# Start-up sequence ahead of the main loop: order of the tensor-engine and vector-engine work for the first batch

A Trainium2 kernel in raw Bass, reviewed for correctness before it was run.

## The reference

~~~python
import numpy as np
import jax
import jax.numpy as jnp
def _softmax(x, axis=-1):
    return jax.nn.softmax(x, axis=axis)
def _gelu(x):
    return jax.nn.gelu(x, approximate=True)
def _silu(x):
    return jax.nn.silu(x)
def _sigmoid(x):
    return jax.nn.sigmoid(x)
def _layernorm(x, axis=-1, eps=1e-05):
    m = jnp.mean(x, axis=axis, keepdims=True)
    v = jnp.var(x, axis=axis, keepdims=True)
    return (x - m) / jnp.sqrt(v + eps)
def _scatter_add(tgt, idx, src, axis=0):
    return tgt.at[idx].add(src)
def _segment_sum(src, seg, n):
    return jax.ops.segment_sum(src, seg, n)
kernel_name = 'mk_seq_preln_d1_jaxref_r8_ad2240'
def setup_inputs(seed: int=0):
    np.random.seed(seed)
    _w = jnp.asarray
    def _L0_attn_setup():
        import jax, jax.numpy as jnp
        import numpy as np
        B, S, D, H, R = (2, 256, 128, 16, 64)
        HD = D // H
        VOCAB = 2 * R + 1
        key = jax.random.key(seed)
        ks = jax.random.split(key, 7)
        s = 0.02
        return {'x': jax.random.normal(ks[0], (B, S, D), jnp.float32), 'W_qkv': jax.random.normal(ks[1], (D, 3 * D), jnp.float32) * s, 'b_qkv': jnp.zeros((3 * D,), jnp.float32), 'W_out': jax.random.normal(ks[2], (D, D), jnp.float32) * s, 'b_out': jnp.zeros((D,), jnp.float32), 'rel_emb_k': jax.random.normal(ks[3], (VOCAB, HD), jnp.float32) * s, 'rel_emb_v': jax.random.normal(ks[4], (VOCAB, HD), jnp.float32) * s}
    _L0_attn_in = _L0_attn_setup()
    def _L0_ffn_setup():
        import jax, jax.numpy as jnp
        import numpy as np
        NUM_EXPERTS = 8
        TOP_K = 2
        key = jax.random.key(seed)
        ks = jax.random.split(key, 5)
        B, L, E, H, N = (2, 256, 128, 256, NUM_EXPERTS)
        return {'x': jax.random.normal(ks[0], (B, L, E), dtype=jnp.float32), 'gate_kernel': jax.random.normal(ks[1], (E, N), dtype=jnp.float32) / np.sqrt(E), 'w0_kernel': jax.random.normal(ks[2], (N, E, H), dtype=jnp.float32) / np.sqrt(E), 'w1_kernel': jax.random.normal(ks[3], (N, E, H), dtype=jnp.float32) / np.sqrt(E), 'wo_kernel': jax.random.normal(ks[4], (N, H, E), dtype=jnp.float32) / np.sqrt(H)}
    _L0_ffn_in = _L0_ffn_setup()
    _d = {'L0_attn_x': _L0_attn_in['x'], 'L0_attn_W_qkv': _L0_attn_in['W_qkv'], 'L0_attn_b_qkv': _L0_attn_in['b_qkv'], 'L0_attn_W_out': _L0_attn_in['W_out'], 'L0_attn_b_out': _L0_attn_in['b_out'], 'L0_attn_rel_emb_k': _L0_attn_in['rel_emb_k'], 'L0_attn_rel_emb_v': _L0_attn_in['rel_emb_v'], 'L0_ffn_gate_kernel': _L0_ffn_in['gate_kernel'], 'L0_ffn_w0_kernel': _L0_ffn_in['w0_kernel'], 'L0_ffn_w1_kernel': _L0_ffn_in['w1_kernel'], 'L0_ffn_wo_kernel': _L0_ffn_in['wo_kernel']}
    _x0 = _d['L0_attn_x']
    _d['L0_attn_x'] = jax.random.normal(jax.random.fold_in(jax.random.key(seed), 1), (32, 256, 128), dtype=_x0.dtype)
    del _x0
    return _d
def reference(L0_attn_x, L0_attn_W_qkv, L0_attn_b_qkv, L0_attn_W_out, L0_attn_b_out, L0_attn_rel_emb_k, L0_attn_rel_emb_v, L0_ffn_gate_kernel, L0_ffn_w0_kernel, L0_ffn_w1_kernel, L0_ffn_wo_kernel):
    def _L0_attn_ref(x, W_qkv, b_qkv, W_out, b_out, rel_emb_k, rel_emb_v):
        import jax, jax.numpy as jnp
        import numpy as np
        B, S, D, H, R = (2, 256, 128, 16, 64)
        HD = D // H
        VOCAB = 2 * R + 1
        b, s, d = x.shape
        hd = d // H
        idx = jnp.arange(s)
        dist = jnp.clip(idx[None, :] - idx[:, None], -R, R) + R
        pe_k = rel_emb_k[dist]
        pe_v = rel_emb_v[dist]
        qkv = (x @ W_qkv + b_qkv).reshape(b, s, 3, H, hd)
        qkv = jnp.transpose(qkv, (2, 0, 3, 1, 4))
        q, k, v = (qkv[0], qkv[1], qkv[2])
        q = q / jnp.sqrt(jnp.asarray(hd, x.dtype))
        score = jnp.einsum('bhqd,bhkd->bhqk', q, k) + jnp.einsum('bhqd,qkd->bhqk', q, pe_k)
        attn = jax.nn.softmax(score, axis=-1)
        ctx = jnp.einsum('bhqk,bhkd->bhqd', attn, v) + jnp.einsum('bhqk,qkd->bhqd', attn, pe_v)
        ctx = jnp.transpose(ctx, (0, 2, 1, 3)).reshape(b, s, d)
        return ctx @ W_out + b_out
    def _L0_ffn_ref(x, gate_kernel, w0_kernel, w1_kernel, wo_kernel):
        import jax, jax.numpy as jnp
        import numpy as np
        NUM_EXPERTS = 8
        TOP_K = 2
        B, L, E = x.shape
        gate_logits = jnp.einsum('ble,en->bln', x, gate_kernel)
        top_k_weights, top_k_indices = jax.lax.top_k(gate_logits, TOP_K)
        softmax_probs = jax.nn.softmax(top_k_weights.astype(jnp.float32), axis=-1)
        weights = jnp.zeros_like(gate_logits)
        b_idx = jnp.arange(B)[:, None, None]
        l_idx = jnp.arange(L)[:, None]
        weights = weights.at[b_idx, l_idx, top_k_indices].set(softmax_probs)
        layer_w0 = jnp.einsum('ble,neh->blnh', x, w0_kernel)
        layer_w1 = jnp.einsum('ble,neh->blnh', x, w1_kernel)
        layer_mult = jax.nn.silu(layer_w0) * layer_w1
        intermediate = jnp.einsum('blnh,nhe->blne', layer_mult, wo_kernel)
        output = jnp.einsum('blne,bln->ble', intermediate, weights)
        return output
    x = L0_attn_x
    x = x + _L0_attn_ref(_layernorm(x, axis=-1), L0_attn_W_qkv, L0_attn_b_qkv, L0_attn_W_out, L0_attn_b_out, L0_attn_rel_emb_k, L0_attn_rel_emb_v)
    x = x + _L0_ffn_ref(_layernorm(x, axis=-1), L0_ffn_gate_kernel, L0_ffn_w0_kernel, L0_ffn_w1_kernel, L0_ffn_wo_kernel)
    return x
_drawn_inputs = setup_inputs
def setup_inputs(seed=0):
    import zlib
    import numpy as np
    out = dict(_drawn_inputs(seed))
    spreads = {'L0_attn_b_qkv': (0.0, 0.1), 'L0_attn_b_out': (0.0, 0.1)}
    factors = {'L0_attn_W_qkv': 4.046, 'L0_attn_rel_emb_k': 32.378, 'L0_attn_rel_emb_v': 4.447}
    for name, (base, spread) in spreads.items():
        noise = np.random.default_rng([zlib.crc32(name.encode()), seed]).standard_normal(out[name].shape)
        drawn = base * np.exp(spread * noise) if base else spread * noise
        out[name] = jnp.asarray(drawn.astype(out[name].dtype))
    for name, factor in factors.items():
        out[name] = (out[name] * factor).astype(out[name].dtype)
    return out
~~~

## The kernel before

This version passed the check below.

Parts that the change does not touch are left out, as marked.

~~~python
from contextlib import ExitStack
import numpy as np
import concourse.bass as bass
from concourse import mybir
from concourse.alu_op_type import AluOpType as ALU
F32 = mybir.dt.float32
F32R = mybir.dt.float32r
U32 = mybir.dt.uint32
ACT = mybir.ActivationFunctionType
AX = mybir.AxisListType
P = 128
NB, S, D = 32, 256, 128
H, HD = 16, 8
R = 64
NC = S // P
UH = 8
HU = 4
NU = NB * H // UH
NE, HID = 8, 256
NM = HID // P
BT = 512
NK = NB * S // BT
WIN = R + P
PITCH = WIN + P
VS = 32
EPS = 1e-5
BIG = 3.0e38
def counted(eng, reg, count):
# ... lines 29 to 31 left out
    return reg
class Num:
    def __init__(self, v, i):
        self.v, self.i = v, i
    def __mul__(self, k):
        return Num(self.v * k, self.i * k)
    def __add__(self, k):
        return Num(self.v + k, self.i + k)
    def __sub__(self, k):
        return self + (-k)
def layer_program(nc, x, w_qkv, w_out, gate, w0, w1, wo, bqk, bv, bout, ek_win, ek_ref, ev_rows, ev_edge,
                  ident_in, sel_in, pick_in, iota_in, mask_in, out):
    ctx = ExitStack()
    with ctx:
        def sb(name, shape, dt=F32):
            return ctx.enter_context(nc.sbuf_tensor(name, shape, dt))
        def bank(name):
            return ctx.enter_context(nc.psum_tensor(name, [P, 512], F32))
        def sem(name):
            return ctx.enter_context(nc.semaphore(name))
# ... lines 52 to 84 left out
        val = sb("val", [P, 2, NC, H, VS])
        lrow = sb("lrow", [P, 2, NC, HU, WIN])
        bias = sb("bias", [P, NC, UH, S])
        sneg = sb("sneg", [P, 2, NC, S])
# ... lines 89 to 134 left out
        lscr = nc.dram_tensor("lscr", [2, NC, P, HU, PITCH], F32, kind="Internal").ap()
        pscr = nc.dram_tensor("pscr", [2, NC, P, HU, PITCH], F32, kind="Internal").ap()
        x1d = nc.dram_tensor("x1d", [NB * S, D], F32, kind="Internal").ap()
        CST, IST = P * HU * PITCH, HU * PITCH
        def by_key(half, c):
            return bass.AP(lscr.tensor, (half * NC + c) * CST + P - 1, [[IST - 1, P], [PITCH, HU], [1, WIN]])
        def by_offset(half, c):
            return bass.AP(pscr.tensor, (half * NC + c) * CST + c, [[IST + 1, P], [PITCH, HU], [1, WIN]])
        x_v = x.rearrange("(b c p) d -> b p c d", c=NC, p=P)
        x1_v = x1d.rearrange("(b c p) d -> b p c d", c=NC, p=P)
# ... lines 145 to 187 left out
        LOOP = (4, 15)
        LAST = NK + 2
        def iterations(eng, body):
            for i in range(LOOP[0]):
                body(Num(i, i))
            with eng.Fori(*LOOP) as t:
                body(Num(t, LOOP[0] + 1))
            for i in range(LOOP[1], LAST + 1):
                body(Num(i, i))
        block = ctx.enter_context(nc.Block())
        @block.sync
        def _(sp):
# ... lines 200 to 217 left out
            def store_l(u, half):
                ready0 = counted(sp, counts[0], u * UH + HU * (half + 1))
                if u.i >= 1:
                    ready1 = counted(sp, counts[1], u * 32)
# ... lines 222 to 227 left out
            def load_bias(u, half):
# ... lines 229 to 233 left out
                if u.i >= 1:
                    sp.wait_ge(s_ttr, ready1)
                heads = slice(HU * half, HU * half + HU)
                for c in range(NC):
                    sp.dma_start(bias[:, c, heads, R * c:R * c + WIN], by_key(half, c)).then_inc(s_br[half], 16)
            def store_p(u, half, par):
# ... lines 240 to 244 left out
                if u.i >= 1:
                    sp.wait_ge(s_pr[half], ready1)
                heads = slice(HU * half, HU * half + HU)
                for c, at in ((0, P - 1), (1, 0)):
                    sp.dma_start(pscr[half, c, :, :, at:at + WIN],
                                 prob[:, par, c, heads, R * c:R * c + WIN]).then_inc(s_pw[half], 16)
            def load_prel(u, half):
                ready0 = counted(sp, counts[0], u * 32 + 32)
                if u.i >= 1:
                    ready1 = counted(sp, counts[1], (u - 1) * UH + HU * (half + 1))
                    ready2 = counted(sp, counts[2], (u - 1) * 4 + 2 * (half + 1))
                sp.wait_ge(s_margin, 16 * 8)
                sp.wait_ge(s_pw[half], ready0)
                if u.i >= 1:
                    sp.wait_ge(s_rt_ps, ready1)
                    sp.wait_ge(s_tail, ready2)
                heads = slice(HU * half, HU * half + HU)
                for c in range(NC):
                    sp.dma_start(prel[:, c, heads, :], by_offset(half, c)).then_inc(s_pr[half], 16)
            for half in range(2):
                store_l(Num(0, 0), half)
                load_bias(Num(0, 0), half)
            def body(t):
                for s in range(4):
# ... lines 269 to 330 left out
        def _(gp_):
# ... lines 332 to 345 left out
            gp_.wait_ge(s_mh, 1)
            spread(Num(0, 0))
            spread(Num(1, 1))
            gp_.wait_ge(s_boot, 1)
            def body(t):
# ... lines 351 to 408 left out
        def _(pe):
# ... lines 410 to 422 left out
            def project(b):
# ... lines 424 to 428 left out
                lx[0] = [(s_qk32, b * 2 + 2)]
            def stack(b, g):
                lx_free()
                pe.wait_ge(s_hi, (b + 1).v)
# ... lines 433 to 436 left out
                              start=False, stop=True)
                last.then_inc(s_stk_ps, 1)
                lx[0] = [(s_stk, b * 4 + g + 1)]
            def values(b):
                lx_free()
                for c in range(NC):
                    last = mm(LX[:, D * c:D * c + D], xnT[:, P * c:P * c + P], wqkv_sb[:, 2 * D:3 * D],
                              start=True, stop=True)
                last.then_inc(s_v_ps, 1)
                lx[0] = [(s_v, b + 1)]
            def rel_logits(u, par, half, n):
                g, j = 2 * half + n // 4, n % 4
                lx_free()
                if n % 4 == 0:
                    pe.wait_ge(s_stk, (u * 2 + n // 4 + 1).v)
                rows = slice(32 * j, 32 * j + 32)
                for c in range(NC):
                    last = mm(LX[:, WIN * c:WIN * c + WIN], qk[rows, par, g, 0, P * c:P * c + P], ek[rows, c, :],
                              start=True, stop=True)
                last.then_inc(s_l_ps, 1)
                lx[0] = [(s_l, u * UH + n + 1)]
            def scores(u, par, half, n):
                g, j = 2 * half + n // 4, n % 4
                if u.i > 0 or n > 0:
                    pe.wait_ge(s_ttr, (u * 16 + 2 * n).v)
                rows = slice(32 * j, 32 * j + 32)
                for c in range(NC):
                    last = mm(SB_[:, S * c:S * c + S], qk[rows, par, g, 0, P * c:P * c + P], qk[rows, par, g, 1, :],
                              start=True, stop=True)
                last.then_inc(s_s, 1)
            def transposes(u, upar, n):
                if n < 2:
                    pe.wait_ge(s_exp, (u * 16 + 14 + 2 * n).v)
                if u.i > 0 or n > 0:
                    pe.wait_ge(s_pt, (u * UH + n).v)
                for kc in range(NC):
                    for c in range(NC):
                        last = tr(PT[:, S * kc + P * c:S * kc + P * c + P], prob[:, upar, c, n, P * kc:P * kc + P],
                                  ident[:, :])
                last.then_inc(s_pt_ps, 1)
            def band_transposes(u, n, spread):
                if u.i > 0 or n > 0:
                    pe.wait_ge(s_rt, (u * UH + n).v)
                if spread is not None and spread.i > 0:
                    pe.wait_ge(s_we, spread.v)
                if n % 4 == 0:
                    pe.wait_ge(s_pr[n // 4], (u * 32 + 32).v)
                for c, at in ((0, R), (1, 0)):
                    last = tr(RT[:, P * c:P * c + P], prel[:, c, n, at:at + P], ident[:, :])
                last.then_inc(s_rt_ps, 1)
            def context(u, batches, par, half, n):
                if n == 0:
                    pe.wait_ge(s_v, batches.v)
                    if u.i > 0:
                        pe.wait_ge(s_cT, (u * 1).v)
                pe.wait_ge(s_pt, (u * UH + n + 2).v)
                pe.wait_ge(s_rt, (u * UH + n + 2).v)
                for kc in range(NC):
                    for m in (n, n + 1):
                        mm(o_of(m), val[:, par, kc, UH * half + m, :], pT[:, m % 2, kc, :], start=(kc == 0), stop=False)
                for c in range(NC):
                    for m in (n, n + 1):
                        last = mm(o_of(m)[:, P * c:P * c + P], ev[:, c, :], rT[:, m % 2, P * c:P * c + P],
                                  start=False, stop=(c == 1))
                        if c == 1:
                            last.then_inc(s_pv, 1)
            def o_of(m):
                return PV[32 * (m % 4):32 * (m % 4) + 32, S * (m // 4):S * (m // 4) + S]
            def hidden(o, i, e, m):
                cols = slice(P * m, P * m + P)
                mm(o[:, :], w01_hi[:, i, e, cols], xw_hi[:, :], start=True, stop=False)
                mm(o[:, :], w01_hi[:, i, e, cols], xw_lo[:, :], start=False, stop=False)
                return mm(o[:, :], w01_lo[:, i, e, cols], xw_hi[:, :], start=False, stop=True)
            def hidden_half(k, q):
                if 0 <= k.i < NK:
                    p, e, m = q // 2, q // 4, (q // 2) % 2
                    kp = k * (NE * NM) + p
                    if q % 2 == 0:
                        if p == 0:
                            pe.wait_ge(s_xw_hi, (k + 1).v)
                            pe.wait_ge(s_xw_lo, (k + 1).v)
                            if k.i == 0:
                                pe.wait_ge(s_part, 4)
                                pe.wait_ge(s_const2, 16 * 4)
                        if kp.i > 0:
                            pe.wait_ge(s_ag, (kp * 1).v)
                        hidden(H0, 0, e, m).then_inc(s_h0, 1)
                    else:
                        if kp.i > 0:
                            pe.wait_ge(s_ug, (kp * 1).v)
                        hidden(H1, 1, e, m).then_inc(s_h1, 1)
            pe.wait_ge(s_const, 16 * 12)
            rows_T(Num(0, 0))
            project(Num(0, 0))
            pe.wait_ge(s_boot, 1)
            for g in range(4):
                stack(Num(0, 0), g)
            values(Num(0, 0))
            for n in range(UH):
                rel_logits(Num(0, 0), 0, 0, n)
            def body(t):
                lx[0] = [(s_l, t * 32 + 8 if t.i < NK else Num(NU * UH, NU * UH))]
                if 0 <= (t * 2 - 2).i < NB:
                    lx[0].append((s_cnT, t * 2 - 1))
                rt_spread = (t - 2) * NE + 1 if 0 <= (t - 2).i < NK else None
                for s in range(4):
                    u = t * 4 + s
                    half = s % 2
                    for n in range(UH):
                        q = s * UH + n
                        v = u - 1
                        batches = t * 2 + (s + 1) // 2
                        if 0 <= v.i < NU:
                            transposes(v, (s + 1) % 2, n)
                        if q == 31:
                            hidden_half(t - 2, q)
                        if u.i + 1 < NU:
                            rel_logits(u + 1, ((s + 1) // 2) % 2, (s + 1) % 2, n)
                        if u.i < NU:
                            scores(u, (s // 2) % 2, half, n)
                        if 0 <= v.i < NU:
                            band_transposes(v, n, rt_spread)
                            rt_spread = None
                        k = t - 2
                        if q < 31:
                            hidden_half(k, q)
                        if s % 2 == 0:
                            b = t * 2 + s // 2 + 1
                            if b.i < NB:
                                if n == 1:
                                    rows_T(b)
                                if n == 3:
                                    project(b)
                                if n in (5, 6):
                                    stack(b, n - 5)
                        else:
                            b = t * 2 + (s - 1) // 2 + 1
                            if b.i < NB:
                                if n in (0, 1):
                                    stack(b, n + 2)
                                if n == 2:
                                    values(b)
                        if s % 2 == 1:
                            pb = t * 2 + (s - 3) // 2
                            if 0 <= pb.i < NB:
                                if n in (3, 4):
                                    c = n - 3
                                    lx_free()
                                    pe.wait_ge(s_cT, (pb * 2 + 2).v)
                                    for g in range(4):
                                        last = tr(LX[:, P * g:P * g + P], cT[:, g, P * c:P * c + P], ident[:, :])
                                    last.then_inc(s_cx_ps, 1)
                                    lx[0] = [(s_t2, pb * 2 + c + 1)]
                                if n == 6:
                                    lx_free()
                                    pe.wait_ge(s_cn, (pb * 2 + 2).v)
                                    for c in range(NC):
                                        last = tr(LX[:, P * c:P * c + P], cn[:, c, :], ident[:, :])
                                    last.then_inc(s_cnT_ps, 1)
                                    lx[0] = [(s_cnT, pb + 1)]
                            pb = t * 2 + (s - 1) // 2 - 2
                            if n == 5 and 0 <= pb.i < NB:
                                lx_free()
                                pe.wait_ge(s_wl, (pb + 1).v)
                                for c in range(NC):
                                    last = tr(LX[0:2 * NE, P * c:P * c + P], wr[:, c, :].bitcast(F32), ident[:, :])
                                last.then_inc(s_ws_ps, 1)
                                lx[0] = [(s_ws, pb + 1)]
                        else:
                            pb = t * 2 + s // 2 - 2
                            if 0 <= pb.i < NB:
                                if n == 0:
                                    lx_free()
                                    if pb.i == 0:
                                        pe.wait_ge(s_const2, 16 * 4)
                                    pe.wait_ge(s_cnT, (pb + 1).v)
                                    for c in range(NC):
                                        last = mm(LX[:, P * c:P * c + P], cnT[:, P * c:P * c + P], wout_sb[:, :],
                                                  start=True, stop=True)
                                    last.then_inc(s_op_ps, 1)
                                    lx[0] = [(s_x1, pb + 1)]
                                if n == 2:
                                    lx_free()
                                    pe.wait_ge(s_xn2, (pb * 2 + 2).v)
                                    for c in range(NC):
                                        last = tr(LX[:, P * c:P * c + P], xn2[:, c, :], ident[:, :])
                                    last.then_inc(s_xs_ps, 1)
                                    lx[0] = [(s_xs, pb + 1)]
                                if n == 4:
                                    lx_free()
                                    pe.wait_ge(s_xs, (pb + 1).v)
                                    o = BT // 2 * ((s // 2) % 2)
                                    for c in range(NC):
                                        last = mm(LX[:, NE * c:NE * c + NE], xs[:, o + P * c:o + P * c + P],
                                                  gate_sb[:, :], start=True, stop=True)
# ... lines 632 to 663 left out
        def _(act):
# ... lines 665 to 677 left out
            def take_stack(b, par, g):
                act.wait_ge(s_stk_ps, (b * 4 + g + 1).v)
                f(qk[:, par, g, :, :], LX[:, :].rearrange("p (w s) -> p w s", w=2), ACT.Copy).then_inc(s_stk, 1)
            take_xnT(Num(0, 0))
            hi_parts(Num(0, 0))
            act.wait_ge(s_boot, 1)
            for g in range(4):
                take_stack(Num(0, 0), 0, g)
            def body(t):
                for s in range(4):
# ... lines 688 to 743 left out
                            par = (s // 2 + 1) % 2
                            if b.i < NB:
                                if n == 1:
                                    take_xnT(b)
                                if n == 5:
                                    take_stack(b, par, 0)
                            pb = t * 2 + s // 2 - 2
                            if 0 <= pb.i < NB:
                                o = BT // 2 * ((s // 2) % 2)
                                if n == 2:
                                    act.wait_ge(s_xs_ps, (pb + 1).v)
                                    if pb.i >= 2:
                                        act.wait_ge(s_xw_hi, ((t - 2) + 1).v)
                                        act.wait_ge(s_xw_lo, ((t - 2) + 1).v)
                                    f(xs[:, o:o + S], LX[:, 0:S], ACT.Copy).then_inc(s_xs, 1)
                                if n == 6:
                                    act.wait_ge(s_gd, (pb + 1).v)
                                    f(ge[:, :], gd[:, :], ACT.Exp).then_inc(s_ge, 1)
                        else:
                            b = t * 2 + (s - 1) // 2 + 1
                            par = ((s - 1) // 2 + 1) % 2
                            if b.i < NB and n == 0:
                                take_stack(b, par, 2)
                            pb = t * 2 + (s - 3) // 2
                            if 0 <= pb.i < NB and n == 6:
                                act.wait_ge(s_cnT_ps, (pb + 1).v)
                                act.wait_ge(s_v_ps, (pb + 3).v if pb.i + 2 < NB else NB)
                                f(cnT[:, :], LX[:, 0:S], ACT.Copy).then_inc(s_cnT, 1)
                            pb = t * 2 + (s - 1) // 2 - 2
                            if 0 <= pb.i < NB and n == 5:
                                o = BT // 2 * (((s - 1) // 2) % 2)
                                act.wait_ge(s_ws_ps, (pb + 1).v)
                                if pb.i >= 2:
                                    act.wait_ge(s_ww, ((t - 2) + 1).v)
                                f(ws[:, o:o + S], LX[0:2 * NE, 0:S], ACT.Copy).then_inc(s_ws, 1)
            iterations(act, body)
        @block.vector
        def _(dve):
            counts = [dve.alloc_register(f"dve_count{i}") for i in range(3)]
            V = nc.vector
            def sums(b, loads, par):
                dve.wait_ge(s_x[par], (loads * 16).v)
                if b.i >= 1:
                    dve.wait_ge(s_mv, (b * 2).v)
                for c in range(NC):
                    V.bn_stats(stat[:, c, :], xt[:, par, c, :]).then_inc(s_st, 1)
            def aggregate(b):
                ready0 = counted(dve, counts[0], b * 2 + 2)
                if b.i >= 1:
                    ready1 = counted(dve, counts[1], b * 2)
                dve.wait_ge(s_const, 16 * 12)
                dve.wait_ge(s_st, ready0)
                if b.i >= 1:
                    dve.wait_ge(s_xn, ready1)
                for c in range(NC):
                    V.bn_aggr(mv[:, c, :], stat[:, c, :]).then_inc(s_mv, 1)
            def normalise(b, par):
                dve.wait_ge(s_rs, (b + 1).v)
                if b.i >= 1:
                    dve.wait_ge(s_xnT_ps, (b * 1).v)
                for c in range(NC):
                    V.tensor_scalar(xn[:, c, :], xt[:, par, c, :], mv[:, c, 0:1], rstd[:, c:c + 1],
                                    ALU.subtract, ALU.mult).then_inc(s_xn, 1)
            def take_qk(b):
                dve.wait_ge(s_qk_ps, (b + 1).v)
                if b.i >= 1:
                    dve.wait_ge(s_lo, (b * 1).v)
                    dve.wait_ge(s_hi, (b * 1).v)
                V.tensor_scalar(qk32[:, 0, :], LX[:, 0:S], bqk_sb[:, 0:1], float(HD) ** -0.5,
                                ALU.add, ALU.mult).then_inc(s_qk32, 1)
                V.tensor_scalar(qk32[:, 1, :], LX[:, S:2 * S], bqk_sb[:, 1:2], None, ALU.add).then_inc(s_qk32, 1)
            def lo_parts(b):
                dve.wait_ge(s_hi, (b + 1).v)
                if b.i >= 1:
                    dve.wait_ge(s_stk_ps, (b * 4).v)
                V.tensor_tensor(qk_lo[:, :, :], qk32[:, :, :], qk_hi[:, :, :].bitcast(F32),
                                ALU.subtract).then_inc(s_lo, 1)
            def take_stack(b, par, g):
                dve.wait_ge(s_stk_ps, (b * 4 + g + 1).v)
                V.tensor_copy(qk[:, par, g, :, :], LX[:, :].rearrange("p (w s) -> p w s", w=2)).then_inc(s_stk, 1)
            def take_values(b, par):
                dve.wait_ge(s_v_ps, (b + 1).v)
                if b.i >= 2:
                    dve.wait_ge(s_pv, ((b - 1) * 16).v)
                V.tensor_tensor(val[:, par, :, :, 0:HD],
                                LX[:, 0:2 * D].rearrange("p (c h d) -> p c h d", c=NC, d=HD),
                                bv_sb[:, :].rearrange("p (h d) -> p h d", d=HD).unsqueeze(1).to_broadcast([P, NC, H, HD]),
                                ALU.add).then_inc(s_v, 1)
            def take_l(u, n):
                dve.wait_ge(s_l_ps, (u * UH + n + 1).v)
                if n % 4 == 0 and u.i >= 1:
                    dve.wait_ge(s_lw[n // 4], (u * 32).v)
                V.tensor_copy(lrow[:, n // 4, :, n % 4, :],
                              LX[:, 0:2 * WIN].rearrange("p (c w) -> p c w", c=NC)).then_inc(s_l, 1)
            b0 = Num(0, 0)
            sums(b0, b0 + 1, 0)
            aggregate(b0)
            V.memset(val[:, :, :, :, :], 0.0).then_inc(s_const_dve, 1)
            V.memset(ev[:, :, :], 0.0).then_inc(s_const_dve, 1)
            normalise(b0, 0)
            V.memset(bias[:, 0, :, WIN:S], 0.0)
            V.memset(bias[:, 1, :, 0:R], 0.0).then_inc(s_const_dve, 1)
            dve.wait_ge(s_const_dve, 3)
            V.memset(val[:, :, :, :, HD:HD + 1], 1.0)
            dve.wait_ge(s_const, 16 * 12)
            V.tensor_copy(sel[:, :, :].rearrange("p g m -> p (g m)"), sel_f)
            V.tensor_copy(pick[:, :, :].rearrange("p e m -> p (e m)"), pick_f)
            for c in range(NC):
                V.tensor_scalar(ek_w[:, c, :], ek_w[:, c, :], ek_r[:, c:c + 1], None,
                                ALU.subtract).then_inc(s_const_dve, 1)
            dve.wait_ge(s_const_dve, 5)
            V.tensor_copy(ek_hi[:, :, :], ek_w[:, :, :]).then_inc(s_const_dve, 1)
            dve.wait_ge(s_const_dve, 6)
            V.tensor_tensor(ek_w[:, :, :], ek_w[:, :, :], ek_hi[:, :, :].bitcast(F32),
                            ALU.subtract).then_inc(s_const_dve, 1)
            V.tensor_scalar(ek_hi[:, :, :], ek_hi[:, :, :].bitcast(F32), mask[:, 0:1], None,
                            ALU.mult).then_inc(s_const_dve, 1)
            dve.wait_ge(s_const_dve, 8)
            V.scalar_tensor_tensor(ek[:, :, :], ek_w[:, :, :], mask[:, 1:2], ek_hi[:, :, :].bitcast(F32),
                                   ALU.mult, ALU.add)
            for c in range(NC):
                V.tensor_tensor(ev[:, c, 0:HD], ev_r[:, :], edge[:, 1 - c, 0:HD], ALU.subtract)
                V.tensor_tensor(ev_tail[:, c, :], edge[:, c, :], edge[:, 1 - c, :],
                                ALU.subtract).then_inc(s_const_dve, 1)
            V.memset(cn[:, :, :], 0.0).then_inc(s_boot, 1)
            take_qk(b0)
            lo_parts(b0)
            sums(b0 + 1, b0 + 1, 1)
            aggregate(b0 + 1)
            take_values(b0, 0)
            for n in range(UH):
                take_l(b0, n)
            def head_logits(u, n):
                ready0 = counted(dve, counts[0], u * UH + n + 1)
                if n % 4 == 0:
                    ready1 = counted(dve, counts[1], u * 32 + 32)
                if u.i > 0 or n > 1:
                    ready2 = counted(dve, counts[2], u * 16 + 2 * n - 2)
                dve.wait_ge(s_const, 16 * 12)
                dve.wait_ge(s_s, ready0)
                if n % 4 == 0:
                    dve.wait_ge(s_br[n // 4], ready1)
                if u.i > 0 or n > 1:
                    dve.wait_ge(s_exp, ready2)
                for c in range(NC):
                    V.tensor_tensor_reduce(out=sneg[:, n % 2, c, :], in0=SB_[:, S * c:S * c + S],
                                           in1=bias[:, c, n, :], scale=-1.0, scalar=BIG,
                                           op0=ALU.add, op1=ALU.min,
                                           accum_out=nmax[:, n % 2, c:c + 1]).then_inc(s_ttr, 1)
            def tails(u, slot, n, prev, at):
                hf = n // 4
                dve.wait_ge(s_pr[hf], (u * 32 + 32).v)
                bp = ((slot - 1) // 2) % 2
                h0 = UH * ((slot + 1) % 2) + HU * hf
                if prev is not None and prev.i > 0:
                    dve.wait_ge(s_t1, prev.v)
                V.tensor_reduce(tail[:, bp, at // P, h0:h0 + HU],
                                prel[:, at // P, HU * hf:HU * hf + HU, at:at + R],
                                AX.X, ALU.add).then_inc(s_tail, 1)
            def x1_stats(b):
                dve.wait_ge(s_x1, (b + 1).v)
                for c in range(NC):
                    V.bn_stats(stat2[:, c, :], x1[:, c, :]).then_inc(s_st2, 1)
            def x1_aggr(b):
                ready = counted(dve, counts[0], b * 2 + 2)
                dve.wait_ge(s_const, 16 * 12)
                dve.wait_ge(s_st2, ready)
                for c in range(NC):
                    V.bn_aggr(mv2[:, c, :], stat2[:, c, :]).then_inc(s_mv2, 1)
            def x1_normalise(b):
                dve.wait_ge(s_rs2, (b + 1).v)
                if b.i >= 1:
                    dve.wait_ge(s_xs_ps, (b * 1).v)
                for c in range(NC):
                    V.tensor_scalar(xn2[:, c, :], x1[:, c, :], mv2[:, c, 0:1], rstd2[:, c:c + 1],
                                    ALU.subtract, ALU.mult).then_inc(s_xn2, 1)
            def gate_top(b):
                ready = counted(dve, counts[0], b + 1)
                dve.wait_ge(s_const, 16 * 12)
                dve.wait_ge(s_lg, ready)
                for c in range(NC):
                    V.max(top[:, c, :], lg[:, c, :]).then_inc(s_top, 1)
            def gate_place(b):
                ready = counted(dve, counts[0], b * 2 + 2)
                dve.wait_ge(s_const, 16 * 12)
                dve.wait_ge(s_top, ready)
                for c in range(NC):
                    V.max_index(topi[:, c, :], top[:, c, :], lg[:, c, :]).then_inc(s_topi, 1)
                V.tensor_tensor(gd[:, :], top[:, :, 1], top[:, :, 0], ALU.subtract).then_inc(s_gd, 1)
            def gate_place_float(b):
                dve.wait_ge(s_topi, (b * 2 + 2).v)
                V.tensor_copy(topf[:, :, :], topi[:, :, :]).then_inc(s_topf, 1)
            def gate_sum(b):
                dve.wait_ge(s_ge, (b + 1).v)
                V.tensor_scalar(gs[:, :], ge[:, :], 2.0, 2.0, ALU.mult, ALU.add).then_inc(s_gs, 1)
            def gate_first(b):
                dve.wait_ge(s_gs, (b + 1).v)
                V.reciprocal(gp[:, 0, :], gs[:, :]).then_inc(s_gp1, 1)
            def gate_second(b):
                dve.wait_ge(s_gp1, (b + 1).v)
                V.tensor_tensor(gp[:, 1, :], ge[:, :], gp[:, 0, :], ALU.mult).then_inc(s_gp2, 1)
            def gate_one_hot(b):
                dve.wait_ge(s_topf, (b + 1).v)
                dve.wait_ge(s_gp2, (b + 1).v)
                for c in range(NC):
                    for i, w_ in ((0, wa), (1, wb)):
                        V.tensor_scalar(w_[:, c, :], iota[:, :], topf[:, c, i:i + 1],
                                        gp[:, i, c:c + 1], ALU.is_equal, ALU.mult).then_inc(s_oh, 1)
            def gate_weights(b):
                dve.wait_ge(s_oh, (b * 4 + 4).v)
                V.tensor_tensor(wf[:, :, :], wa[:, :, :], wb[:, :, :], ALU.add).then_inc(s_wf, 1)
            def gate_hi(b):
                dve.wait_ge(s_wf, (b + 1).v)
                if b.i >= 1:
                    dve.wait_ge(s_ws_ps, (b * 1).v)
                V.tensor_copy(wr[:, :, 0:NE], wf[:, :, :]).then_inc(s_wh, 1)
            def gate_lo(b):
                dve.wait_ge(s_wh, (b + 1).v)
                V.tensor_tensor(wr[:, :, NE:2 * NE], wf[:, :, :], wr[:, :, 0:NE].bitcast(F32),
                                ALU.subtract).then_inc(s_wl, 1)
            EVEN = {(1, 0): x1_stats, (1, 1): x1_aggr, (2, 0): x1_normalise, (5, 0): gate_top, (5, 1): gate_place,
                    (6, 0): gate_place_float, (7, 0): gate_sum, (7, 1): gate_first}
            ODD = {(0, 0): gate_second, (0, 1): gate_one_hot, (1, 0): gate_weights, (1, 1): gate_hi, (2, 0): gate_lo}
            def context_sum(b, c):
                i = b * 2 + c
                rows = LX[:, :].rearrange("p (h v) -> p h v", v=VS)
                dve.wait_ge(s_cx_ps, (i + 1).v)
                dve.wait_ge(s_t1, (i + 1).v)
# ... lines 972 to 985 left out
            def body(t):
                for s in range(4):
# ... lines 988 to 994 left out
                    for n in range(UH):
                        q = s * UH + n
                        k = t - 2
                        def small(half_step):
# ... lines 999 to 1003 left out
                            if even and b.i < NB and (n, half_step) == (4, 1):
                                lo_parts(b)
                            if even and b.i < NB and (n, half_step) == (0, 1):
                                normalise(b, par)
                            nb = b + 1
                            if not even and nb.i < NB and (n, half_step) == (5, 1):
                                sums(nb, t + 2, (par + 1) % 2)
                            if not even and nb.i < NB and (n, half_step) == (6, 1):
                                aggregate(nb)
                            if s == 3 and (n, half_step) == (6, 0) and 0 <= (t - 1).i < NK:
                                dve.wait_ge(s_ws, (t * 2).v)
# ... lines 1015 to 1043 left out
                        if even and b.i < NB:
                            if n == 3:
                                take_qk(b)
                            if n == 6:
                                take_stack(b, par, 1)
# ... lines 1049 to 1061 left out
                        if not even and b.i < NB:
                            if n == 1:
                                take_stack(b, par, 3)
                            if n == 2:
                                take_values(b, par)
                        if not even and 0 <= cb.i < NB and n in (3, 4):
                            context_sum(cb, n - 3)
# ... lines 1069 to 1080 left out
def kernel(L0_attn_x, L0_attn_W_qkv, L0_attn_b_qkv, L0_attn_W_out, L0_attn_b_out, L0_attn_rel_emb_k,
# ... lines 1082 to 1091 left out
    d_of = np.arange(P) % HD
    ek_win = c_(np.stack([rk[o][:, d_of].T for o in offs], axis=1))
    ek_ref = c_(np.stack([rk[r][d_of] for r in refs], axis=1))
    ev_edge = c_(np.stack([np.broadcast_to(np.tile(rv[r], H), (P, D)) for r in (0, 2 * R)], axis=1))
    sel = np.zeros((P, 16, P), np.float32)
# ... lines 1097 to 1105 left out
    part = (np.arange(P) % 32) // HD
    mask = c_(np.stack([part % 2 == 0, part % 2 == 1], axis=1).astype(np.float32))
    arrays = {
        "x": c_(np.asarray(L0_attn_x).reshape(NB * S, D)), "w_qkv": c_(L0_attn_W_qkv), "w_out": c_(L0_attn_W_out),
# ... lines 1110 to 1117 left out
    aps = [nc.dram_tensor(n, a.shape, mybir.dt.from_np(a.dtype), kind="ExternalInput").ap() for n, a in arrays.items()]
    out = nc.dram_tensor("out", (NB * S, D), F32, kind="ExternalOutput").ap()
# ... lines 1120 to 1123 left out
~~~

## The change

The change shortens the start-up of the fused attention and expert layer. The tensor engine now computes the first four relative-position logits as soon as the first query/key stack is taken, and the next four after the second stack. The remaining stacks and the value projection, which are needed later, move behind them. The vector engine does its constant fills while the first rows load, takes q and k earlier, prepares their low parts before the boot signal, and drains the logits before the values.

~~~diff
--- before.py
+++ after.py
@@ -528,13 +528,15 @@
             pe.wait_ge(s_const, 16 * 12)
             rows_T(Num(0, 0))
             project(Num(0, 0))
             pe.wait_ge(s_boot, 1)
-            for g in range(4):
-                stack(Num(0, 0), g)
+            for half in range(2):
+                stack(Num(0, 0), half)
+                for n in range(HU * half, HU * half + HU):
+                    rel_logits(Num(0, 0), 0, 0, n)
+            stack(Num(0, 0), 2)
+            stack(Num(0, 0), 3)
             values(Num(0, 0))
-            for n in range(UH):
-                rel_logits(Num(0, 0), 0, 0, n)
             def body(t):
                 lx[0] = [(s_l, t * 32 + 8 if t.i < NK else Num(NU * UH, NU * UH))]
                 if 0 <= (t * 2 - 2).i < NB:
                     lx[0].append((s_cnT, t * 2 - 1))
@@ -835,25 +837,26 @@
                     dve.wait_ge(s_lw[n // 4], (u * 32).v)
                 V.tensor_copy(lrow[:, n // 4, :, n % 4, :],
                               LX[:, 0:2 * WIN].rearrange("p (c w) -> p c w", c=NC)).then_inc(s_l, 1)
             b0 = Num(0, 0)
-            sums(b0, b0 + 1, 0)
-            aggregate(b0)
             V.memset(val[:, :, :, :, :], 0.0).then_inc(s_const_dve, 1)
             V.memset(ev[:, :, :], 0.0).then_inc(s_const_dve, 1)
-            normalise(b0, 0)
             V.memset(bias[:, 0, :, WIN:S], 0.0)
             V.memset(bias[:, 1, :, 0:R], 0.0).then_inc(s_const_dve, 1)
             dve.wait_ge(s_const_dve, 3)
             V.memset(val[:, :, :, :, HD:HD + 1], 1.0)
+            sums(b0, b0 + 1, 0)
+            aggregate(b0)
+            normalise(b0, 0)
             dve.wait_ge(s_const, 16 * 12)
             V.tensor_copy(sel[:, :, :].rearrange("p g m -> p (g m)"), sel_f)
             V.tensor_copy(pick[:, :, :].rearrange("p e m -> p (e m)"), pick_f)
             for c in range(NC):
                 V.tensor_scalar(ek_w[:, c, :], ek_w[:, c, :], ek_r[:, c:c + 1], None,
                                 ALU.subtract).then_inc(s_const_dve, 1)
             dve.wait_ge(s_const_dve, 5)
             V.tensor_copy(ek_hi[:, :, :], ek_w[:, :, :]).then_inc(s_const_dve, 1)
+            take_qk(b0)
             dve.wait_ge(s_const_dve, 6)
             V.tensor_tensor(ek_w[:, :, :], ek_w[:, :, :], ek_hi[:, :, :].bitcast(F32),
                             ALU.subtract).then_inc(s_const_dve, 1)
             V.tensor_scalar(ek_hi[:, :, :], ek_hi[:, :, :].bitcast(F32), mask[:, 0:1], None,
@@ -864,16 +867,15 @@
             for c in range(NC):
                 V.tensor_tensor(ev[:, c, 0:HD], ev_r[:, :], edge[:, 1 - c, 0:HD], ALU.subtract)
                 V.tensor_tensor(ev_tail[:, c, :], edge[:, c, :], edge[:, 1 - c, :],
                                 ALU.subtract).then_inc(s_const_dve, 1)
+            lo_parts(b0)
             V.memset(cn[:, :, :], 0.0).then_inc(s_boot, 1)
-            take_qk(b0)
-            lo_parts(b0)
             sums(b0 + 1, b0 + 1, 1)
             aggregate(b0 + 1)
-            take_values(b0, 0)
             for n in range(UH):
                 take_l(b0, n)
+            take_values(b0, 0)
             def head_logits(u, n):
                 ready0 = counted(dve, counts[0], u * UH + n + 1)
                 if n % 4 == 0:
                     ready1 = counted(dve, counts[1], u * 32 + 32)
~~~

## The check

The check is the build for the chip, then a run in the instruction-level simulator with its race detector on. The run must end, and the outputs must be finite and agree with the reference within bounds. The ways it can end:

A. it passes
B. a data race: two accesses to the same memory (SBUF, PSUM or DRAM) that nothing orders, a PSUM bank conflict among them
C. a semaphore race: a wait that different increments can meet, or an increment or clear that is not ordered with a wait and can change what the wait sees
D. deadlock or hang: instructions wait on each other for ever, whether the build finds the cycle, the simulator stops, or the run times out
E. NaN or inf turns up in an output or on the way
F. wrong values: finite, but they differ from the reference by more than the check allows
G. a read of memory that was never written or still holds another tile's data, or an access out of bounds
H. the build refuses the kernel: no space, an operand or instruction that the hardware rules do not allow, or a check of the builder such as low-precision accumulation
I. the chip stops the program with an error

## The review, before the run

**PSUM bank `LX`, start-up chain.** PE writes `LX`; ACT and DVE evacuate it. The order rests on `lx[0]`, which `lx_free()` waits on (its body is left out, but every user sets `lx[0]` to the last reader's semaphore).
- `stack(0)` sets `(s_stk, 1)`. `rel_logits` 0 waits for it and for `s_stk >= 1`.
- `rel_logits` 0 to 3 chain on `s_l` 1 to 4. `stack(1)` waits for `s_l >= 4`.
- `rel_logits` 4 waits for `s_stk >= 2`, and logits 4 to 7 take `s_l` to 8.
- `stack(2)` waits for `s_l >= 8`, `stack(3)` for `s_stk >= 3`, and `values` for `s_stk >= 4`.
- `values` then sets `lx[0] = [(s_v, b + 1)]`, that is `(s_v, 1)`.

Inside the prologue every reuse is ordered.

**`LX` at the entry to the loop (least trusted).** `body(t)` begins by discarding that state: `lx[0] = [(s_l, t * 32 + 8 if t.i < NK else ...)]`.
- At t = 0 this gives `(s_l, 8)`. The `s_cnT` append is skipped because t*2-2 = -2.
- The line assumes that the last user of `LX` before a body is `rel_logits` n = 7. That holds between trips as long as `u.i + 1 < NU`: s = 3, n = 7 ends at (4t+4)*8+8 = 32(t+1)+8. It also held for the old prologue.
- In the new prologue the last user is `values(Num(0, 0))`, read by DVE in `take_values(b0, 0)`, which signals `s_v`.

The first PE work of body 0 is at s = 0, n = 0.
- `transposes` is skipped because v = -1, and `hidden_half` is skipped because k = -2.
- `rel_logits(u + 1, 0, 1, 0)` runs next. `lx_free()` waits for `s_l >= 8`, already met before `stack(2)`.
- Its other wait is `s_stk >= 1*2+0+1 = 3`, already met because `values` waited for 4.
- It then writes `LX[:, 0:384]`, while DVE reads `LX[:, 0:2 * D]`, columns 0 to 255.

DVE starts that read only when `s_v_ps` reaches 1, which the last `values` matmul signals. PE's next matmuls follow immediately. The only PE wait on `s_v` outside `lx` is in `context`, far later. So DVE's read and PE's write of the same bytes are unordered. They are also two engines in one bank and quadrant, which the Trainium skill's PSUM page says the hardware does not arbitrate. If the write wins, batch 0's `val` would hold relative logits, but the race detector should object first.

**Other `LX` readers.** `take_l` waits for `s_l_ps >= n+1`. ACT `take_stack` waits for `s_stk_ps >= g+1`. Both are safe.

**Deadlock.**
- `take_qk` needs `s_qk_ps`. PE issues `project` before its `s_boot` wait.
- `lo_parts` needs `s_hi`. ACT runs `hi_parts` before its `s_boot` wait.
- DVE can therefore reach the `s_boot` increment.
- Afterwards DVE takes eight logits and then values, matching PE's new order. No cycle is found.

**`s_const_dve` counts.** Increments stay in order: three fills, two `ek_w` subtractions (5), `ek_hi` (6), two more (8), two `ev_tail` (10). The waits at 3, 5, 6 and 8 match.

**`qk`.** Heads 0 to 3 use g = 0 and heads 4 to 7 use g = 1. Each is gated by its own `s_stk` value. `stack` waits for `s_hi`.

**`stat`, `mv`, `xn`.** `sums(b0 + 1)` waits for `s_mv >= 2`, and its `aggregate` waits for `s_xn >= 2`. The move past the fills changes nothing.

**`val`, `bias`, `lrow`.** The zero fill of `val` is waited for before the ones column. `take_values` writes columns 0 to 7, disjoint from column 8. `lrow` has no earlier reader for u = 0.

**Shapes, dtypes, numerics.** No operand changes, so the build and accuracy carry over from the passing version.

Chances: A 4, B 88, C 2, D 2, E 0.5, F 2.5, G 0.5, H 0.3, I 0.2 percent.

Forecast: B.

## The result

The version failed with a data race.

~~~text
PsumBankConflict: PSUM bank conflict (core 0): DVE READ(lx_b) and the earlier PE WRITE(lx_b) both use PSUM bank 1, partitions 0-31, and nothing orders them: the earlier instruction is PE instruction #40 and engine DVE is only synchronized with PE instructions through #38. Two engines may not access one 2048-byte PSUM bank within the same 32-partition quadrant at the same time, reads included and whether or not their bytes overlap (here partitions 0-127 on PE and 0-127 on DVE): the bank is one single-ported RAM per partition and the hardware does not arbitrate. On trn2 the NEFF runs to completion and NRT reports TRAINIUM_NC_ERROR_TYPE_PSUM_COLLISION (NRT_EXEC_COMPLETED_WITH_ERR, code 1004), a colliding read can return corrupted data and a colliding Activation or DVE write is mostly dropped; measured for every pairing of a PE write, an Activation read or write and a DVE read or write in one block, clean across quadrants and across banks. Order the two with a semaphore wait, or put them on different banks. (neuron-cc's scheduler fences such pairs, in a pass concourse does not run; Tile serializes the accesses to each PSUM bank.)
Prior Instruction I-2156 :  PE Matmult out=[dt.float32@lx_b_set+192:[[512, 128], [1, 192]]] in=[dt.float32r@ek_set+192:[[384, 32], [1, 192]], dt.float32r@qk_set+1152:[[4096, 32], [1, 128]]] start_tensor_calc=True stop_tensor_calc=True tile_size=(32, 128) tile_position=(0, 0)  update:S[s_l_ps]++1
Current Instruction I-11351 : DVE TensorTensor wait:S[s_v_ps]>=1 out=[dt.float32@val_set:[[2048, 128], [32, 32], [1, 8]]] in=[dt.float32@lx_b_set:[[512, 128], [1, 256]], dt.float32@bv_sb_set:[[128, 128], [0, 2], [1, 128]]] op=AluOpType.add  update:S[s_v]++1
~~~

## The repair

A later version passed the same check. Against the failing version:

~~~diff
--- before.py
+++ after.py
@@ -534,18 +534,20 @@
                 for n in range(HU * half, HU * half + HU):
                     rel_logits(Num(0, 0), 0, 0, n)
             stack(Num(0, 0), 2)
             stack(Num(0, 0), 3)
             values(Num(0, 0))
             def body(t):
                 lx[0] = [(s_l, t * 32 + 8 if t.i < NK else Num(NU * UH, NU * UH))]
                 if 0 <= (t * 2 - 2).i < NB:
                     lx[0].append((s_cnT, t * 2 - 1))
+                if t.i == 0:
+                    lx[0].append((s_v, Num(1, 1)))
                 rt_spread = (t - 2) * NE + 1 if 0 <= (t - 2).i < NK else None
                 for s in range(4):
                     u = t * 4 + s
                     half = s % 2
                     for n in range(UH):
                         q = s * UH + n
                         v = u - 1
                         batches = t * 2 + (s + 1) // 2
                         if 0 <= v.i < NU:
~~~

## Why

**The cause.** `LX` is one PSUM bank that PE, ACT and DVE share. PE keeps the condition for its next use in `lx[0]`, and each user stores there the semaphore of whoever will drain the bank. `values` stores `lx[0] = [(s_v, b + 1)]`, which for the first batch is `(s_v, 1)`. The first line of PE's loop body replaces the list without looking at it:

`lx[0] = [(s_l, t * 32 + 8 if t.i < NK else Num(NU * UH, NU * UH))]`

At t = 0 that is `(s_l, 8)`, and no `s_cnT` entry is added because `t * 2 - 2` is -2.

Before the change this replacement did no harm. The prologue ended with eight `rel_logits`, so `lx[0]` already held `(s_l, 8)`. The first of those logits had itself waited for `(s_v, 1)`.

After the change the prologue ends with `values(Num(0, 0))`, so the replacement throws away a wait that has not yet been made.

**Order of events.**
- `stack(Num(0, 0), 2)` follows logit 7, whose entry is `(s_l, 8)`, so `s_l` is already 8 before `values` is issued.
- `values` finishes and raises `s_v_ps` to 1, which releases DVE's `take_values(b0, 0)`.
- PE enters body 0. At s = 0, n = 0, `transposes` and `hidden_half` are skipped, because v is -1 and the block index is -2.
- `rel_logits(u + 1, ...)` runs with u + 1 = 1, half 1, n = 0. Its waits, `s_l` at 8 and `s_stk` at 3, are already met, and it writes columns 0 to 383 of `LX`.
- DVE reads columns 0 to 255 of the same bank, and nothing puts its read before that write.

**The message confirms the pair.**
- The PE instruction reads `qk_set+1152`. That is g = 2 at 512 elements each, plus 128 for c = 1, with par = 0.
- It writes `lx_b_set+192`, which is `WIN * c` for c = 1, and updates `s_l_ps`. This is the second matmul of that `rel_logits`.
- The DVE instruction waits `S[s_v_ps]>=1`, writes `val_set` and updates `s_v`. That is `take_values`.
- DVE is synchronised through PE #38 and the conflict is with #40. This fits #38 as the last matmul of `values`, with #39 and #40 as the two logit matmuls.

Only this one use of `LX` is exposed. The next `rel_logits` waits for `s_l` at 9, which comes from a `take_l` that DVE issues after `take_values`.

**The repair.** The two added lines append `(s_v, Num(1, 1))` to `lx[0]` when `t.i == 0`. The first `LX` write of body 0 must then wait until `take_values` has completed and raised `s_v` to 1. This is the missing write-after-read order, so it cures the fault and does not merely silence the check. The condition is true only in trip 0, because the trips inside `Fori` carry `t.i` = 5.

The repair has no other hunk. The passing version keeps the split of stacks and logits, and all the reordered DVE work. Those parts are therefore not at fault in themselves; the fault was the new last user together with the hard-coded entry state.

**Not settled.** The body of `lx_free` is left out. That it waits for every entry of the list is inferred from the existing `s_cnT` append and from the passing run. The run stopped at the conflict, so it does not show what `val` would have held.

## On a chip

Yes, it can do harm, depending on whether the accesses overlap in time: the Trainium skill's page "PSUM — Partial Sum Buffer" says the hardware does not arbitrate two engines in one bank and quadrant, that the run ends with status 1004, and that colliding reads mostly return wrong data. By the code, the damaged read would put wrong numbers into `val` for batch 0; even with no cycle in common, a write that landed before the read would leave relative logits, with `bv_sb` added, there. No chip run is shown.

## The review in hindsight

The review was right in letter, place and mechanism. The deciding step was to set the last user of `LX` in the new prologue against the state that `body(t)` assumes: "In the new prologue the last user is `values(Num(0, 0))`, read by DVE in `take_values(b0, 0)`, which signals `s_v`." It then walked body 0 to the first PE instruction that touches the bank and showed that both waits, `s_l >= 8` and `s_stk >= 3`, were already met. The tool named that `rel_logits`, by its second matmul, and `take_values`.

It also checked that the same line was sound between trips as long as `u.i + 1 < NU` and for the old prologue, which explains why the earlier version passed. It did not say how long the exposure lasts. The next `rel_logits` waits for `s_l` at 9, so only one use is at risk, and a single extra wait in trip 0 is enough.

## What to carry to other kernels

When a builder tracks a shared buffer's last reader in Python state, look for every place that overwrites this state with an assumed value, above all at the top of a loop body. After work before the loop is reordered, work out again what the last use before the first trip is, and compare it with the assumed value. A wait for a count that the same engine has already waited for adds no new order, as long as the semaphore has not been cleared or lowered in between. In PSUM the order between two engines is owed per bank and quadrant, even where the bytes differ.
